# A change to a kernel

A Trainium2 kernel in raw Bass. Each change is traced through the code before it is run; then its result is given, and at the end why.

## The kernel

This version passes the check below. Parts that the changes do not touch are left out, as marked.

~~~python
import math
from contextlib import ExitStack
import concourse.bass as bass
from concourse import mybir
F32 = mybir.dt.float32
I32 = mybir.dt.int32
BF16 = mybir.dt.bfloat16
ALU = mybir.AluOpType
ACT = mybir.ActivationFunctionType
AX = mybir.AxisListType
P = 128
NEG = -9.0e15
# ... lines 13 to 25 left out
SORTED = 48
# ... lines 27 to 31 left out
    def sb(name, shape, dt=F32):
        return ctx.enter_context(nc.sbuf_tensor(name, shape, dt))
    def ps(name, shape, dt=F32):
        return ctx.enter_context(nc.psum_tensor(name, shape, dt))
    def sem(name):
        return ctx.enter_context(nc.semaphore(name))
# ... lines 38 to 55 left out
def segment_tops(eng, src, width, cand, seg, begun=0):
# ... lines 57 to 70 left out
class Search:
# ... lines 72 to 77 left out
        self.width = width
# ... lines 79 to 132 left out
    def begin(self, eng, tiles=2):
# ... lines 134 to 138 left out
        last, tau = self.sorted[:, :, SORTED - 1], self.sorted[:, :, SORTED]
# ... lines 140 to 165 left out
    def solve_halving(self, eng, cand, halvings, low_bits=LOW_BITS, first_step=FIRST_STEP):
# ... lines 167 to 170 left out
        width = cand[0].shape[1]
# ... lines 172 to 234 left out
    def end(self, eng, both_ways, tiles=2, spills=False):
# ... lines 236 to 283 left out
        eng.tensor_scalar(all_of("scale"), all_of(strict), 2.0 ** -24, 1.0 - 2.0 ** -24, ALU.mult, ALU.add)
# ... lines 285 to 364 left out
        eng.tensor_scalar(one("scale"), one("strict"), 2.0 ** -24, 1.0 - 2.0 ** -24, ALU.mult, ALU.add)
# ... lines 366 to 396 left out
        eng.match_replace(out=self.work[:, :], in_to_replace=self.hits[:, k, 8 * n:8 * n + 8], in_values=src,
                          imm_value=BIG_E)
    def drop_ties(self, eng, k):
        eng.match_replace(out=self.work[:, ::-1], in_to_replace=self.drops[:, k, :], in_values=self.work[:, ::-1],
                          imm_value=-1.0)
# ... lines 402 to 405 left out
    def select(self, eng, k, e_pad, kind, flag, regs, both_ways, found=False, late=None):
# ... lines 407 to 465 left out
def layer0(nc, d, dims, H, ident):
    N, NP, T = dims
    PAIRS = T // 2
    CH = 512
    SEGS = [-(-NP // g) for g in SEG]
    NC = -(-NP // CH)
# ... lines 472 to 479 left out
    with ExitStack() as ctx:
        sb, ps, sem = scope(nc, ctx)
# ... lines 482 to 485 left out
        adj = [sb(f"adj{i}", [P, NP]) for i in range(2)]
# ... lines 487 to 491 left out
        rowmax, negmax, total, kept = (
# ... lines 493 to 497 left out
        UT = sb("UT", [P, 2, 2, P])
        qs = [sb(f"qs{i}", [P, P]) for i in range(2)]
        gate, pool_gate = sb("gate", [P, 1]), sb("pool_gate", [P, 1])
# ... lines 501 to 506 left out
        tr = [ps(f"tr{i}", [P, CH]) for i in range(2)]
# ... lines 508 to 525 left out
        adj_loaded = [sem(f"l0_adj_loaded{i}") for i in range(2)]
# ... lines 527 to 534 left out
        tr_ready = sem("l0_tr_ready")
# ... lines 536 to 556 left out
        def seq(step, p, slot):
            return (p + step * PAIRS) * 2 + slot
        def over_pairs(eng, pair, tail=1):
# ... lines 560 to 580 left out
        def over_pairs_with_rows(eng, pair, ahead=1):
# ... lines 582 to 591 left out
        def chunk(step, p, slot, c):
            base = PROJ + step * T * NC
            if step == 0 and at(p, 0):
                base = FIRST_PROJ
            if step == 1 and at(p, 0):
                return base + (slot * WHOLE + c if c < WHOLE else 2 * WHOLE + slot)
            return base + (p * 2 + slot) * NC + c
        def bank(step, p, slot, c):
            return chunk(step, p if isinstance(p, int) else 2, slot, c) % 2
        with nc.Block() as block:
            @block.sync
            def _(eng):
                for h in half_of:
                    eng.dma_start(W3T[:, h], d["W3T"]).then_inc(xt_loaded, 16)
                eng.dma_start(XT[:, :], d["x_t"]).then_inc(xt_loaded, 16)
                eng.dma_start(W1T[:, :], d["W1T"]).then_inc(in_loaded, 16)
                for h in half_of:
                    eng.dma_start(W2T[:, h], d["W2T"]).then_inc(in_loaded, 16)
                eng.dma_start(XR[0][:, :, 0:P], d["x_rows"]).then_inc(rows_loaded, 16)
                eng.dma_start(H[:, :, :], d["x_rows"]).then_inc(rows_loaded, 16)
                eng.dma_start(UT[:, 0, :, :], d["U1T"]).then_inc(rows_loaded, 16)
                eng.dma_start(UT[:, 1, :, :], d["U2T"]).then_inc(rows_loaded, 16)
                for hop in range(2):
                    with eng.Fori(0, PAIRS) as q:
                        for k in range(2):
                            eng.wait_ge(adj_free, seq(hop, q, k) + 1)
                            eng.dma_start(adj[k][:, :], d["adjT"][bass.ds((q * 2 + k) * P, P), :]).then_inc(adj_loaded[k], 16)
                eng.wait_ge(addedA, 2 * PAIRS)
                eng.wait_ge(addedR, UNITS)
            @block.gpsimd
            def _(eng):
# ... lines 623 to 731 left out
            def _(eng):
# ... lines 733 to 735 left out
                for step in range(2):
# ... lines 737 to 760 left out
                    def logits(p, k):
                        for c in range(NC):
                            logit(p, k, c)
                    def rows_of(u, hop, k):
# ... lines 765 to 770 left out
                        for j in range(T):
                            mm = eng.matmul(accR[:, :], adj[k][:, j * P:(j + 1) * P], xf[:, j, :],
# ... lines 773 to 779 left out
                    def turn_rows(u, s):
                        eng.wait_ge(rowR_ready, u * 2 + 2)
                        for k in range(2):
                            mm = eng.transpose(xt[:, k, :], rawR[s][k][:, 0:P], ident[:, :])
                        mm.then_inc(xtR_ready, 1)
                    def update_rows(u, hop):
                        eng.wait_ge(xTR_ready, u + 1)
                        for k in range(2):
                            mm = eng.matmul(zp[:, k, :], xT[:, k, :], UT[:, 0, hop, :], start=True, stop=True)
                        mm.then_inc(zR_ready, 1)
                    def turn_flags(p):
                        eng.wait_ge(flags_ready, turn_of(step, p) + 1)
                        eng.wait_ge(rowA_ready, seq(step, p, 0) + 1)
                        for k in range(1 if at(p, PAIRS) else 2):
                            mm = eng.transpose(flagT[:, k, :], find.flags[:, k:k + 1], ident[:, :])
                        if step == 1 and not at(p, PAIRS):
                            eng.matmul(slots, ones, find.counts[:, 1, :], start=True, stop=False)
                            mm = eng.matmul(slots, upto, find.counts[:, 0, :], start=False, stop=True)
                        mm.then_inc(flagT_ready, 1)
# ... lines 799 to 805 left out
                    def take_rows(p):
                        eng.wait_ge(slots_ready, p + 1)
                        for k in range(2):
                            mm = eng.matmul(taken, hot[k],
                                            XR[1][:, bass.ds(p * 2 + k, 1), :].rearrange("p a n -> p (a n)"),
                                            start=False, stop=at(p, PAIRS - 1) and k == 1)
                        mm.then_inc(taken_ready, 1)
                    def project_taken():
# ... lines 814 to 816 left out
                        eng.transpose(xt[:, 0, :], taken_rows[:, 0:P], ident[:, :]).then_inc(taken_turned, 1)
# ... lines 818 to 821 left out
                    def update_taken():
                        eng.wait_ge(rowA_ready, seq(step, PAIRS, 0) + 2)
                        eng.transpose(xt[:, 0, :], rowA[0][:, :], ident[:, :]).then_inc(xtA_ready, 1)
                        eng.wait_ge(xTA_ready, turn_of(step, PAIRS) + 1)
                        eng.matmul(zp[:, 0, :], xT[:, 0, :], UT[:, 1, step, :], start=True, stop=True).then_inc(zA_ready, 1)
                    def place_taken():
                        eng.wait_ge(home_ready, 1)
                        eng.wait_ge(lg_free, 2 + chunk(step, PAIRS, 0, NC - 1) + 1)
                        eng.wait_ge(wT_ready, (seq(step, PAIRS, 0) + 1) * NC)
                        eng.wait_ge(zsA_ready, turn_of(step, PAIRS) + 2)
                        for c in range(NC):
                            if c >= 4:
                                eng.wait_ge(placed_read, c - 3)
                            for t in range(c * 4, min(c * 4 + 4, T)):
                                mm = eng.matmul(place_banks[c % 4][:, (t % 4) * P:(t % 4 + 1) * P],
                                                home[:, t * P:(t + 1) * P], zsA[:, 0, :], start=True, stop=True)
                            mm.then_inc(placed, 1)
                    def attend_part(p, b, k, c):
# ... lines 840 to 842 left out
                        if c < NC:
                            sl = cols(c)
                            for j in range(sl.start // P, sl.stop // P):
                                o = j * P - sl.start
                                mm = eng.transpose(tr[(k * NC + c) % 2][:, o:o + P],
                                                   e[b][k][:, j * P:(j + 1) * P], ident[:, :])
                            mm.then_inc(tr_ready, 1)
                        if c > 0:
# ... lines 851 to 854 left out
                            for j in range(sl.start // P, sl.stop // P):
                                o = j * P - sl.start
                                mm = eng.matmul(accA[:, :], wT[(k * NC + c - 1) % 2][:, o:o + P], xa[:, j, 0:P],
                                                start=(j == 0), stop=(j == T - 1))
                            if c == NC:
                                mm.then_inc(accA_ready, 1)
                                eng.drain()
                                eng.sem_inc(wT_free, 1)
                            else:
                                mm.then_inc(wT_free, 1)
# ... lines 865 to 867 left out
                    def turn_attended(p):
                        eng.wait_ge(rowA_ready, seq(step, p, 1) + 2)
                        eng.wait_ge(zsA_ready, turn_of(step, p) + 1)
                        for k in range(2):
                            mm = eng.transpose(xt[:, k, :], rowA[k][:, :], ident[:, :])
                        mm.then_inc(xtA_ready, 1)
                    def update(p):
                        eng.wait_ge(xTA_ready, turn_of(step, p) + 1)
                        for k in range(2):
                            mm = eng.matmul(zp[:, k, :], xT[:, k, :], UT[:, 1, step, :], start=True, stop=True)
                        if step == 1:
                            mm.then_inc(zA_ready, 1)
# ... lines 880 to 967 left out
                    if step == 0:
# ... lines 969 to 981 left out
                        for c in range(1, NC):
                            eng.wait_ge(lg_free, 2 + chunk(0, 0, 1, NC - 1) + c + 1)
# ... lines 984 to 1011 left out
            def _(eng):
# ... lines 1013 to 1016 left out
                for step in range(2):
# ... lines 1018 to 1022 left out
                    def copy_logit_of(st, p, b, k, c):
                        sl = cols(c, N)
                        eng.wait_ge(lg_ready, chunk(st, p, k, c) + 1)
# ... lines 1026 to 1047 left out
                    def exps(p, b, k):
                        eng.wait_ge(negmax_ready, seq(step, p, k) + 1)
# ... lines 1050 to 1062 left out
                    def copy_rows_of(u, s, hop, k):
# ... lines 1064 to 1068 left out
                        else:
                            eng.activation(rawR[s][k][:, 0:P], accR[:, 0:P], ACT.Copy,
                                           scale=inv_sums[:, bass.ds((u - PAIRS) * 2 + k, 1)])\
# ... lines 1072 to 1085 left out
                    def copy_weights(p, k, c):
                        n = seq(step, p, k) * NC + c
                        sl = cols(c)
                        eng.wait_ge(tr_ready, n + 1)
# ... lines 1090 to 1093 left out
                    def copy_row(p, b, k):
                        if k == 0:
                            eng.wait_ge(addedA, turn_of(step, p))
                        eng.wait_ge(accA_ready, seq(step, p, k) + 1)
# ... lines 1098 to 1139 left out
                    def copy_taken():
# ... lines 1141 to 1147 left out
                        eng.wait_ge(qs_free, seq(step, PAIRS, 0) + 1)
# ... lines 1149 to 1238 left out
            def _(eng):
                flag = eng.alloc_register("round_flag")
# ... lines 1241 to 1251 left out
                for step in range(2):
                    def tops(p, b, k, begun=0):
                        eng.wait_ge(lg_free, 2 + chunk(step, p, k, NC - 1) + 1)
# ... lines 1255 to 1259 left out
                        eng.tensor_scalar(negmax[k], rowmax[k], -1.0, None, ALU.mult).then_inc(negmax_ready, 1)
# ... lines 1261 to 1349 left out
                    def find_homes():
# ... lines 1351 to 1359 left out
                        eng.wait_ge(tr_ready, seq(step, PAIRS - 1, 0) * NC)
# ... lines 1361 to 1365 left out
                    def taken_batch():
                        eng.wait_ge(lg_free, 2 + chunk(step, PAIRS, 0, NC - 1) + 1)
# ... lines 1368 to 1372 left out
                        eng.tensor_scalar(negmax[0], rowmax[0], -1.0, None, ALU.mult).then_inc(negmax_ready, 1)
# ... lines 1374 to 1400 left out
                    else:
                        ready = WHOLE * CH
                        for k in range(2):
                            eng.wait_ge(lg_free, 2 + chunk(1, 0, k, WHOLE - 1) + 1)
# ... lines 1405 to 1414 left out
def normalize_and_sum(nc, d, dims, H, ident, diag, epm, negs, first_adj, first_adj_loaded):
    N, NP, T = dims
    HEADS = 3
    BUFS = 4
    HALF = T // 2
    NC = -(-T // 4)
    with ExitStack() as ctx:
        sb, ps, sem = scope(nc, ctx)
# ... lines 1423 to 1430 left out
        adj = [sb(f"g_adj{i}", [P, NP]) for i in range(BUFS)]
        pos = [sb(f"pos{i}", [P, NP], BF16) for i in range(2)]
        neg = [sb(f"neg{i}", [P, NP], BF16) for i in range(2)]
        dblock = [sb(f"dblock{i}", [P, P]) for i in range(2)]
        dsum = [sb(f"dsum{i}", [P, 1]) for i in range(2)]
        WT = sb("gat_WT_s", [P, HEADS, P])
# ... lines 1437 to 1453 left out
        adj_loaded = [sem(f"g_adj_loaded{i}") for i in range(BUFS)]
# ... lines 1455 to 1459 left out
        diag_ready, mask_ready = sem("g_diag_ready"), sem("g_mask_ready")
# ... lines 1461 to 1476 left out
        with nc.Block() as block:
            @block.sync
            def _(eng):
                eng.dma_start(X[:, :, :], d["x_rows"]).then_inc(x_loaded, 16)
                eng.dma_start(shift[:, :], d["ln_b"].partition_broadcast(P)).then_inc(x_loaded, 16)
                eng.dma_start(gain[:, :], d["ln_g"].partition_broadcast(P)).then_inc(x_loaded, 16)
                eng.dma_start(WT[:, :, :], d["gat_WT"]).then_inc(loaded, 16)
                eng.dma_start(av[:, :, :], d["gat_a"]).then_inc(loaded, 16)
                def load(r, q):
                    t = r * BUFS + q
                    eng.wait_ge(adj_free, t + 1)
                    eng.dma_start(adj[q][:, :], d["adjT"][bass.ds(t * P, P), :]).then_inc(adj_loaded[q], 16)
                over_tiles(eng, load)
                eng.dma_start(first_adj[:, :], d["adj"][0:P, :]).then_inc(first_adj_loaded, 16)
                eng.wait_ge(hT_ready, NC)
                eng.dma_start(d["hT"], hT[:, :]).then_inc(stored, 16)
                most = NP - 2 * P
                eng.wait_ge(sums_copied, T)
                eng.dma_start(d["nsT"][:, 0:most], nsT[:, 0:most]).then_inc(stored, 16)
                eng.wait_ge(sums_copied, T + 2)
                eng.dma_start(d["nsT"][:, most:NP], nsT[:, most:NP]).then_inc(stored, 16)
                eng.wait_ge(stored, 48)
            @block.gpsimd
            def _(eng):
                eng.wait_ge(x_loaded, 48)
                for i in range(2):
                    eng.tensor_tensor(X[:, half(i), :], X[:, half(i), :],
                                      shift[:, :].unsqueeze(1).to_broadcast([P, HALF, P]), ALU.add)
                    eng.drain()
                    eng.sem_inc(x_shifted, 1)
            @block.tensor
            def _(eng):
# ... lines 1509 to 1511 left out
                for h in range(HEADS):
                    mm = eng.matmul(vp[:, h, :], WT[:, h, :], av[:, h, :], start=True, stop=True)
                mm.then_inc(v_summed, 1)
                for c in range(NC):
# ... lines 1516 to 1518 left out
                    for j in tiles_of(group(c)):
                        mm = eng.transpose(tp[c % 2][:, (j % 4) * P:(j % 4 + 1) * P], H[:, j, :], ident[:, :])
                    mm.then_inc(hT_turned, 1)
                def support(r, q):
# ... lines 1523 to 1525 left out
                    for j in range(T):
                        mm = eng.matmul(sp[k][:, :], H[:, j, :], adj[q][:, j * P:(j + 1) * P],
                                        start=(j == 0), stop=(j == T - 1))
                def project():
                    eng.wait_ge(hT_ready, NC)
                    eng.wait_ge(v_ready, 1)
                    for j in range(T):
                        mm = eng.matmul(yp[:, j, :], hT[:, j * P:(j + 1) * P],
                                        V[:, :, :].rearrange("p a b -> p (a b)"), start=True, stop=True)
                    mm.then_inc(y_summed, 1)
                def tile(r, q):
                    t, k = r * BUFS + q, q % 2
                    first = isinstance(r, int) and t == 0
# ... lines 1539 to 1543 left out
                    eng.wait_ge(mask_ready, t + 1)
# ... lines 1545 to 1554 left out
            def _(eng):
                eng.sem_inc(sums_copied, 2)
                def squares(n, i):
                    eng.wait_ge(mean_ready, 2 * n + i + 1)
                    for t in tiles_of(half(i)):
                        eng.activation(sq[:, t, :], H[:, t, :], ACT.Square, bias=negmean[:, t:t + 1],
                                       accum_out=var[:, t:t + 1])
                    eng.drain()
                    eng.sem_inc(squared, 1)
                def root(n, i):
                    eng.wait_ge(var_ready, 2 * n + i + 1)
                    eng.activation(var[:, half(i)], var[:, half(i)], ACT.Sqrt).then_inc(std_ready, 1)
                squares(0, 0)
                root(0, 0)
                squares(0, 1)
                root(0, 1)
                squares(1, 0)
                root(1, 0)
                squares(1, 1)
                root(1, 1)
                for c in range(NC):
                    n = min(512, NP - c * 512)
                    eng.wait_ge(hT_turned, c + 1)
                    eng.activation(hT[:, c * 512:c * 512 + n], tp[c % 2][:, 0:n], ACT.Copy).then_inc(hT_ready, 1)
                def copy_sums(r, q):
                    t, k = r * BUFS + q, q % 2
                    eng.wait_ge(sums_ready, t + 1)
                    eng.activation(nsT[:, bass.ds(t * P, P)], sp[k][:, :], ACT.Copy)
                    eng.activation(raw[:, bass.ds(t, 1), :], ep[k][:, :].unsqueeze(1), ACT.Copy)
                    eng.drain()
                    eng.sem_inc(sums_copied, 1)
                over_tiles(eng, copy_sums)
            @block.vector
            def _(eng):
# ... lines 1589 to 1599 left out
                def clear_diagonal(r, q):
                    t, k = r * BUFS + q, q % 2
                    eng.wait_ge(adj_loaded[q], (r + 1) * 16)
                    block_ = adj[q][:, bass.ds(t * P, P)]
                    eng.tensor_tensor(dblock[k][:, :], block_, ident[:, :], ALU.mult)
                    eng.drain()
                    eng.tensor_tensor(block_, block_, dblock[k][:, :], ALU.subtract)
                    eng.tensor_reduce(dsum[k][:, :], dblock[k][:, :], AX.X, ALU.add)
                    eng.drain()
                    eng.sem_inc(diag_ready, 1)
                    eng.tensor_copy(diag[:, bass.ds(t, 1)], dsum[k][:, :])
                def masks(r, q):
                    t, k = r * BUFS + q, q % 2
                    eng.wait_ge(mask_free, t + 1)
                    eng.tensor_scalar(pos[k][:, :], adj[q][:, :], 0.0, None, ALU.is_gt)
                    eng.tensor_scalar(neg[k][:, :], adj[q][:, :], 0.0, 0.0, ALU.is_lt, ALU.add,
                                      accum_out=negs[:, bass.ds(t, 1)])
                    eng.drain()
                    eng.sem_inc(mask_ready, 1)
# ... lines 1619 to 1638 left out
                clear_diagonal(0, 0)
# ... lines 1640 to 1646 left out
                masks(0, 0)
# ... lines 1648 to 1652 left out
                eng.tensor_tensor(y1[:, :, :], y0[:, :, :], Y[:, :, 0, :], ALU.subtract)
# ... lines 1654 to 1656 left out
                eng.tensor_tensor(y0[:, :, :], y1[:, :, :], Y[:, :, 1, :], ALU.subtract)
                eng.drain()
                eng.tensor_copy(Y[:, :, 2, :], y0[:, :, :]).then_inc(y_ready, 1)
                def tile(r, q):
                    if isinstance(r, int) and r == 0 and q == 0:
                        return
                    clear_diagonal(r, q)
                    masks(r, q)
# ... lines 1665 to 1670 left out
                eng.scalar_tensor_tensor(epm[:, :, :], esum[:, :, :], 0.2, esum[:, :, :], ALU.mult, ALU.max)
def gates_and_output(ctx, nc, d, dims, H, ident, diag, room, probs, banks, gs_stored, sup_copied):
    N, NP, T = dims
    CH = 512
    NC = -(-NP // CH)
    UNITS = 2 * NC
    sem = scope(nc, ctx)[2]
    free = [room[:, room.shape[1] - 1, :]] + probs
    used = [0] * len(free)
    def sb(n, name, shape):
        first, used[n] = used[n], used[n] + math.prod(shape[1:])
        part = free[n][:, first:used[n]]
        return part if len(shape) == 2 else part.rearrange("p (a b) -> p a b", b=shape[2])
    hT = room[:, 0, :]
    support = [room[:, 1 + g, :] for g in range(2)]
    OT = room[:, 3, :]
# ... lines 1687 to 1700 left out
    weights = sem("o_weights")
# ... lines 1702 to 1710 left out
    def width(c):
        return min(CH, NP - c * CH)
    def cols(c):
        return slice(c * CH, c * CH + width(c))
# ... lines 1715 to 1718 left out
    def early_loads(eng):
        for g, name in enumerate(("edge", "node")):
            eng.dma_start(Wi[g][:, :], d[f"{name}_WihT"]).then_inc(weights, 16)
            eng.dma_start(Wh[g][:, :], d[f"{name}_WhhT"]).then_inc(weights, 16)
            eng.dma_start(b_in[g][:, :], d[f"{name}_bihT"]).then_inc(weights, 16)
            eng.dma_start(b_h[g][:, :], d[f"{name}_bhhT"]).then_inc(weights, 16)
# ... lines 1725 to 1746 left out
    def products(eng):
        eng.wait_ge(weights, 16 * 8)
        for u in range(UNITS):
            c, g, i = u // 2, u % 2, u % 2
            rp, zp, inp, hnp = (t[:, 0:width(c)] for t in sums[i])
# ... lines 1752 to 1766 left out
        for c in range(NC):
# ... lines 1768 to 1774 left out
            for t in tiles(c):
                mm = eng.transpose(rows_bank(c)[:, (t % 4) * P:(t % 4 + 1) * P], OT[:, t * P:(t + 1) * P],
                                   ident[:, :])
            mm.then_inc(turned, 1)
    def gates(eng):
        eng.wait_ge(biases_ready, 1)
        for u in range(UNITS):
            c, g, i = u // 2, u % 2, u % 2
            n = width(c)
            rp, zp, inp, hnp = sums[i]
            eng.wait_ge(r_summed, u + 1)
            eng.activation(r[i][:, 0:n], rp[:, 0:n], ACT.Sigmoid, bias=b_rz[g][:, 0:1]).then_inc(r_ready, 1)
# ... lines 1787 to 1789 left out
            eng.activation(z[i][:, 0:n], zp[:, 0:n], ACT.Sigmoid, bias=b_rz[g][:, 1:2]).then_inc(z_ready, 1)
            eng.wait_ge(arg_ready, u + 1)
            eng.activation(s[i][:, 0:n], arg[i][:, 0:n], ACT.Sigmoid, scale=2.0, bias=b_new[g][:, :])\
               .then_inc(s_ready, 1)
        for c in range(NC):
            eng.wait_ge(mean_ready, c + 1)
            for t in tiles(c):
                eng.activation(sq[:, t, :], H[:, t, :], ACT.Square, bias=negmean[:, t:t + 1],
# ... lines 1798 to 1802 left out
    def blends(eng):
        eng.wait_ge(weights, 16 * 8)
# ... lines 1805 to 1809 left out
        def candidate(u):
            c, g, i = u // 2, u % 2, u % 2
            n = width(c)
# ... lines 1813 to 1819 left out
        def blend(u):
            c, g, i = u // 2, u % 2, u % 2
            n = width(c)
# ... lines 1823 to 1864 left out
def attention_and_gates(nc, d, dims, H, ident, diag, epm, negs, first_adj, first_adj_loaded):
    N, NP, T = dims
    HEADS = 3
    PAIRS = T // 2
    NC = -(-NP // 512)
    PER_PAIR = 2 * HEADS * NC
    BANKS = 6
    RING = 6
    LEAD = BANKS - 1
    order = [(k, h) for k in range(2) for h in range(HEADS)]
    with ExitStack() as ctx:
        sb, ps, sem = scope(nc, ctx)
# ... lines 1877 to 1883 stand in the diff
        dblock = sb("a_dblock", [P, P])
        mx = [sb(f"a_mx{i}", [P, 1]) for i in range(HEADS)]
        gate = sb("a_gate", [P, 1])
        negmax = [sb(f"a_negmax{i}", [P, 1]) for i in range(HEADS)]
        den = [sb(f"a_den{i}", [P, 1]) for i in range(HEADS)]
        inv = [sb(f"a_inv{i}", [P, 1]) for i in range(HEADS)]
        rows = sb("a_rows", [P, P])
        rowsT = sb("a_rowsT", [P, HEADS, P])
        gs = [sb(f"a_gs{i}", [P, P]) for i in range(2)]
        w = {"flags": sb("a_flags", [P, 32]), "flags_t": sb("a_flags_t", [P, 32]),
             "flag_max": sb("a_flag_max", [P, 1]), "flag_int": sb("a_flag_int", [P, 1], I32)}
# ... lines 1895 to 1900 stand in the diff
        eb_turned = sem("a_eb_turned")
        eb_copied = [sem(f"a_eb_copied{i}") for i in range(2)]
        logit_ready = sem("a_logit_ready")
        exp_ready = sem("a_exp_ready")
        inv_ready = sem("a_inv_ready")
        tr_ready = sem("a_tr_ready")
        pT_ready = sem("a_pT_ready")
        pT_free = sem("a_pT_free")
        acc_ready = sem("a_acc_ready")
        rows_ready = sem("a_rows_ready")
        rt_ready = sem("a_rt_ready")
        rowsT_ready = sem("a_rowsT_ready")
# ... lines 1913 to 1918 stand in the diff
        EB_BANKS = 4
        by_engine = [-(-EB_GROUPS // 2), EB_GROUPS // 2]
        def width(c):
            return min(512, NP - c * 512)
        def blocks(c):
            return range(4 * c, min(4 * c + 4, T))
        def seq(p, n):
# ... lines 1926 to 1931 stand in the diff
                pair(p, False, False)
            pair(PAIRS - 1, False, True)
        with nc.Block() as block:
            @block.sync
            def _(eng):
                for k in range(2):
                    eng.sem_inc(gs_stored[k], 16)
                eng.dma_start(W[:, :, :], d["gat_W"]).then_inc(loaded, 16)
                eng.dma_start(adj[1][:, :], d["adj"][P:2 * P, :]).then_inc(adj_loaded[1], 16)
                for c in range(NC):
                    sl = slice(c * 512, c * 512 + width(c))
                    eng.dma_start(adjT[:, sl], d["adjT"][0:P, sl]).then_inc(adjT_loaded[c], 16)
                def store(p, k):
                    t = p * 2 + k
                    eng.wait_ge(sup_copied, t + 1)
                    eng.dma_start(d["gsT"][:, bass.ds(t * P, P)], gs[k][:, :]).then_inc(gs_stored[k], 16)
                def after(p, k, more_rows, more_turned):
                    if more_rows:
                        eng.wait_ge(logit_ready, seq(p, k * HEADS + HEADS - 1) + 1)
                        eng.dma_start(adj[k][:, :], d["adj"][bass.ds((p * 2 + k + 2) * P, P), :])\
                           .then_inc(adj_loaded[k], 16)
                    if more_turned:
                        for c in range(NC):
                            sl = slice(c * 512, c * 512 + width(c))
                            eng.wait_ge(pT_ready, chunk(p, (k * HEADS + HEADS - 1) * NC + c) + 1)
                            eng.dma_start(adjT[:, sl], d["adjT"][bass.ds((p * 2 + k + 1) * P, P), sl])\
                               .then_inc(adjT_loaded[c], 16)
                after(0, 0, True, True)
                store(0, 0)
                after(0, 1, True, True)
                with eng.Fori(1, PAIRS - 1) as p:
                    store(p - 1, 1)
                    after(p, 0, True, True)
                    store(p, 0)
                    after(p, 1, True, True)
                store(PAIRS - 2, 1)
                after(PAIRS - 1, 0, False, True)
                eng.wait_ge(logit_ready, seq(PAIRS, 0))
                early_loads(eng)
                store(PAIRS - 1, 0)
                store(PAIRS - 1, 1)
                late_load_and_stores(eng)
            @block.tensor
            def _(eng):
                for g in range(EB_GROUPS):
# ... lines 1977 to 1979 left out
                    for j in blocks(c):
                        mm = eng.transpose(tr[g % EB_BANKS][:, (j % 4) * P:(j % 4 + 1) * P],
                                           epm[:, j, h:h + 1].to_broadcast([P, P]), ident[:, :])
                    mm.then_inc(eb_turned, 1)
                for i in range(2):
                    eng.wait_ge(eb_copied[i], by_engine[i])
                eng.wait_ge(loaded, 16)
                def turn(p, g, first, last_read):
                    if g >= PER_PAIR:
                        p, g = p + 1, g - PER_PAIR
                    n, c = g // NC, g % NC
                    if c == 0:
# ... lines 1992 to 2003 stand in the diff
                    if order[n][1] == 0:
                        eng.wait_ge(sup_copied, p * 2 + order[n][0])
                    eng.wait_ge(rowsT_ready, q)
                    eng.transpose(rt, rows[:, :], ident[:, :]).then_inc(rt_ready, 1)
                def project(p, n):
                    k, h = order[n]
                    if h == HEADS - 1:
                        t = p * 2 + k
                        eng.wait_ge(rowsT_ready, seq(p, n) + 1)
                        eng.wait_ge(sup_copied, t)
                        for g in range(HEADS):
                            mm = eng.matmul(sup, W[:, g, :], rowsT[:, g, :],
                                            start=(g == 0), stop=(g == HEADS - 1))
                        mm.then_inc(sup_ready, 1)
                def pair(p, first, last):
# ... lines 2019 to 2025 stand in the diff
                        if before is not None and c == NC - 1:
                            project(*before)
                        eng.wait_ge(pT_ready, chunk(p, g) + 1)
                        if c == 0 and before is not None:
                            eng.wait_ge(rows_ready, seq(p, n))
                        for j in blocks(c):
                            mm = eng.matmul(acc[:, :], pT[g % RING][:, (j % 4) * P:(j % 4 + 1) * P],
                                            H[:, j, :], start=(j == 0), stop=(j == T - 1))
                        mm.then_inc(acc_ready if c == NC - 1 else pT_free, 1)
                for g in range(LEAD):
                    turn(0, g, True, False)
                over_pairs(eng, pair)
                turn_rows(PAIRS - 1, len(order) - 1)
                project(PAIRS - 1, len(order) - 1)
                products(eng)
            @block.scalar
            def _(eng):
                for g in range(0, EB_GROUPS, 2):
                    h, c = g // NC, g % NC
                    eng.wait_ge(eb_turned, g + 1)
                    eng.activation(EB[:, h, c * 512:c * 512 + width(c)], tr[g % EB_BANKS][:, 0:width(c)], ACT.Copy)\
                       .then_inc(eb_copied[0], 1)
                def exp(p, n):
                    if n >= len(order):
                        p, n = p + 1, n - len(order)
                    h = order[n][1]
                    eng.wait_ge(logit_ready, seq(p, n) + 1)
                    eng.activation(prob[h][:, :], prob[h][:, :], ACT.Exp, bias=negmax[h][:, :],
# ... lines 2054 to 2059 stand in the diff
                    eng.activation(rows[:, :], acc[:, :], ACT.Copy, scale=inv[order[n][1]][:, :])\
                       .then_inc(rows_ready, 1)
                def copy_turned(p, n):
                    k, h = order[n]
                    t = p * 2 + k
                    eng.wait_ge(rt_ready, seq(p, n) + 1)
                    if h == 0:
                        eng.wait_ge(sup_ready, t)
                    eng.activation(rowsT[:, h, :], rt, ACT.Copy).then_inc(rowsT_ready, 1)
                    if h == HEADS - 1:
                        eng.wait_ge(sup_ready, t + 1)
                        eng.wait_ge(gs_stored[k], 16 * (p + 1))
                        eng.activation(gs[k][:, :], sup, ACT.Copy, scale=1.0 / HEADS)
                        eng.drain()
                        eng.sem_inc(sup_copied, 1)
                def pair(p, first, last):
                    for n in range(len(order)):
# ... lines 2077 to 2082 stand in the diff
                            copy_turned(*before)
                exp(0, 0)
                exp(0, 1)
                over_pairs(eng, pair)
# ... lines 2087 to 2097 stand in the diff
                load_flag(eng, w, flag, regs)
                for g in range(1, EB_GROUPS, 2):
                    h, c = g // NC, g % NC
                    eng.wait_ge(eb_turned, g + 1)
                    eng.tensor_copy(EB[:, h, c * 512:c * 512 + width(c)], tr[g % EB_BANKS][:, 0:width(c)])\
                       .then_inc(eb_copied[1], 1)
                eng.drain()
                eng.wait_ge(eb_copied[0], by_engine[0])
                def spread_minus():
                    quarters = [slice(q, q + 32) for q in range(0, P, 32)]
                    for h in range(HEADS):
                        with eng.Fori(0, T) as t:
                            eng.tensor_copy(dblock[:, 0:32], epm[:, bass.ds(t, 1), HEADS + h].to_broadcast([P, 32]))
                            eng.drain()
                            eng.transpose(dblock[:, 32:64], dblock[:, 0:32])
                            eng.drain()
                            for n, own in enumerate(quarters):
# ... lines 2115 to 2141 stand in the diff
                        eng.wait_ge(tr_ready, (seq(p, n) - 2) * NC)
                    eng.memset(gate[:, :], 0.0)
                    eng.tensor_tensor_reduce(prob[h][:, :], adj[k][:, :], EB[:, h, :], 1.0, -3.0e38,
# ... lines 2145 to 2160 stand in the diff
                        if not (first and g < RING):
                            eng.wait_ge(pT_free, chunk(p, g) - RING + 1)
                        eng.tensor_tensor(pT[g % RING][:, 0:width(c)], tr[g % BANKS][:, 0:width(c)],
                                          adjT[:, c * 512:c * 512 + width(c)], ALU.mult).then_inc(pT_ready, 1)
                def inverse(p, n):
                    eng.wait_ge(exp_ready, seq(p, n) + 1)
                    if not (isinstance(p, int) and p == 0 and n < HEADS):
                        eng.wait_ge(rows_ready, seq(p, n) - HEADS + 1)
                    eng.reciprocal(inv[order[n][1]][:, :], den[order[n][1]][:, :]).then_inc(inv_ready, 1)
# ... lines 2170 to 2180 stand in the diff
    N, NP, T = dims
    with ExitStack() as ctx:
        sb, ps, sem = scope(nc, ctx)
        H = sb("H", [P, T, P])
        ident = sb("ident", [P, P])
        layer0(nc, d, dims, H, ident)
        diag = sb("diag", [P, T])
        epm = sb("epm", [P, T, 6])
        negs = sb("negs", [P, T])
        first_adj, first_adj_loaded = sb("first_adj", [P, NP]), sem("first_adj_loaded")
        normalize_and_sum(nc, d, dims, H, ident, diag, epm, negs, first_adj, first_adj_loaded)
        attention_and_gates(nc, d, dims, H, ident, diag, epm, negs, first_adj, first_adj_loaded)
def kernel(x, adj, L0_gnn_W1, L0_gnn_W2, L0_gnn_W3, L0_gnn_U1, L0_gnn_U2, L0_gnn_ln_g, L0_gnn_ln_b,
# ... lines 2194 to 2200 left out
    T = -(-N // P)
    T += T % 2
    NP = T * P
    rows = np.concatenate([x] + [x[-1:]] * (NP - N), axis=0)
    adj_rows = np.zeros((NP, NP), adj.dtype)
    adj_rows[:N, :N] = adj
    arrays = {
        "x_rows": rows,
        "x_t": c(rows.T),
        "adj": adj_rows,
        "adjT": c(adj_rows.reshape(T, P, T, P).transpose(0, 3, 2, 1)).reshape(NP, NP),
# ... lines 2212 to 2226 left out
    d["hT"] = nc.dram_tensor("hT_scratch", (P, NP), F32, kind="Internal").ap()
# ... lines 2228 to 2232 left out
~~~

## The check

Each version is built for the chip and then run in the instruction-level simulator with its race detector on. The run must end, and the outputs must be finite and agree with the reference within bounds. A version can fail by a data race, a semaphore race, a deadlock, NaN or inf, wrong values, a read of memory that it has not written, or a refusal by the build. The simulator fills memory that was never written with NaN and refuses most reads of bytes that still belong to an earlier tile.

## Change 1, to the kernel above

~~~diff
--- before.py
+++ after.py
@@ -1877,7 +1877,15 @@
         EB = sb("EB", [P, 2 * HEADS, NP])
         adj = [first_adj, sb("a_adj1", [P, NP])]
         adjT = sb("a_adjT", [P, NP])
-        negmask = sb("negmask", [P, NP], mybir.dt.uint8)
+        negmask = [sb(f"negmask{k}", [P, NP], mybir.dt.uint8) for k in range(2)]
+        straight = [sb(f"a_straight{i}", [P, 512]) for i in range(2)]
+        straight_minus = [sb(f"a_straight_minus{i}", [P, 512]) for i in range(2)]
+        mask_gate = sb("a_mask_gate", [P, 1])
+        straight_gate = [sb(f"a_straight_gate{i}", [P, 1]) for i in range(2)]
+        neg_epm = sb("a_neg_epm", [P, T, 6])
+        is_own = sb("a_is_own", [P, T + 3])
+        own_part = sb("a_own_part", [P, 4, P])
+        straight_mask = sb("a_straight_mask", [P, 512], mybir.dt.uint8)
         prob = [sb(f"prob{i}", [P, NP]) for i in range(HEADS)]
         pT = [sb(f"pT{i}", [P, 512]) for i in range(RING)]
         W = sb("gat_W_s", [P, HEADS, P])
@@ -1895,6 +1903,8 @@
         tr = [ps(f"a_tr{i}", [P, 512]) for i in range(BANKS)]
         acc_bank, small_bank = ps("a_acc", [P, 512]), ps("a_small", [P, 512])
         acc, rt, sup = acc_bank[:, 0:P], small_bank[:, 0:P], small_bank[:, P:2 * P]
+        def max_of_row(n):
+            return tr[(n * NC + STRAIGHT) % BANKS][:, 0:P]
         loaded = sem("a_loaded")
         adj_loaded = [first_adj_loaded, sem("a_adj_loaded1")]
         adjT_loaded = [sem(f"a_adjT_loaded{c}") for c in range(NC)]
@@ -1913,6 +1923,9 @@
         sup_ready = sem("a_sup_ready")
         sup_copied = sem("a_sup_copied")
         gs_stored = [sem(f"a_gs_stored{i}") for i in range(2)]
+        diagonal_cleared = sem("a_diagonal_cleared")
+        raw_read, mask_ready = sem("a_raw_read"), sem("a_mask_ready")
+        max_spread, straight_ready = sem("a_max_spread"), sem("a_straight_ready")
         early_loads, late_load_and_stores, products, gates, blends = gates_and_output(
             ctx, nc, d, dims, H, ident, diag, EB, [t[:, :] for t in prob], tr + [acc_bank, small_bank], gs_stored, sup_copied)
         EB_GROUPS = HEADS * NC
@@ -1926,6 +1939,8 @@
             return p * 2 * HEADS + n
         def chunk(p, g):
             return p * PER_PAIR + g
+        STRAIGHT = LEAD
+        assert len(blocks(STRAIGHT)) == 4
         def over_pairs(eng, pair):
             pair(0, True, False)
             with eng.Fori(1, PAIRS - 1) as p:
@@ -1992,12 +2007,17 @@
                         eng.wait_ge(exp_ready, seq(p, n) + 1)
                     if not (first and g < BANKS):
                         eng.wait_ge(pT_ready, chunk(p, g) - BANKS + 1)
+                    if c == STRAIGHT:
+                        eng.wait_ge(logit_ready, seq(p, n) + 1)
+                        eng.transpose(max_of_row(n), mx[order[n][1]][:, 0:1].to_broadcast([P, P]), ident[:, :])\
+                           .then_inc(max_spread, 1)
+                        return
                     for j in blocks(c):
                         mm = eng.transpose(tr[g % BANKS][:, (j % 4) * P:(j % 4 + 1) * P],
                                            prob[order[n][1]][:, j * P:(j + 1) * P], ident[:, :])
                         if last_read and j == 4 * c and len(blocks(c)) > 1:
                             mm.then_inc(pT_free, 1)
-                    mm.then_inc(tr_ready, 1)
+                    mm.then_inc(tr_ready, 2 if c == STRAIGHT - 1 else 1)
                 def turn_rows(p, n):
                     q = seq(p, n)
                     eng.wait_ge(rows_ready, q + 1)
@@ -2019,7 +2039,7 @@
                     for g in range(PER_PAIR):
                         n, c = g // NC, g % NC
                         if g + LEAD < PER_PAIR or not last:
-                            turn(p, g + LEAD, first and g + LEAD < PER_PAIR, c == 0 and not (first and g == 0))
+                            turn(p, g + LEAD, first and g + LEAD < PER_PAIR, c == 1 and not (first and g == 1))
                         before = None if first and n == 0 else (p, n - 1) if n else (p - 1, len(order) - 1)
                         if before is not None and c == 3:
                             turn_rows(*before)
@@ -2054,6 +2074,21 @@
                                    accum_out=den[h][:, :])
                     eng.drain()
                     eng.sem_inc(exp_ready, 1)
+                def exp_straight(p, n):
+                    h = order[n][1]
+                    q = seq(p, n)
+                    eng.wait_ge(max_spread, q + 1)
+                    if not (isinstance(q, int) and q < 2):
+                        eng.wait_ge(pT_ready, (q - 1) * NC)
+                    for to, e in ((straight, h), (straight_minus, HEADS + h)):
+                        for j in blocks(STRAIGHT):
+                            eng.activation(to[n % 2][:, (j % 4) * P:(j % 4 + 1) * P], max_of_row(n), ACT.Relu,
+                                           bias=neg_epm[:, j, e:e + 1])
+                    eng.drain()
+                    for to in (straight, straight_minus):
+                        eng.activation(to[n % 2][:, :], to[n % 2][:, :], ACT.Exp, scale=-1.0)
+                    eng.drain()
+                    eng.sem_inc(straight_ready, 1)
                 def copy_rows(p, n):
                     eng.wait_ge(acc_ready, seq(p, n) + 1)
                     eng.wait_ge(inv_ready, seq(p, n) + 1)
@@ -2077,6 +2112,7 @@
                         before = None if first and n == 0 else (p, n - 1) if n else (p - 1, len(order) - 1)
                         if before is not None:
                             copy_rows(*before)
+                        exp_straight(p, n)
                         if n + 2 < len(order) or not last:
                             exp(p, n + 2)
                         if before is not None:
@@ -2087,11 +2123,46 @@
                 copy_rows(PAIRS - 1, len(order) - 1)
                 copy_turned(PAIRS - 1, len(order) - 1)
                 gates(eng)
+            @block.gpsimd
+            def _(eng):
+                def masks(p, k):
+                    eng.wait_ge(raw_read, p * 2 + k)
+                    eng.tensor_tensor(mask_gate[:, :], ident[:, 0:1], ident[:, 0:1], ALU.add)
+                    eng.tensor_scalar(adj[k][:, :], adj[k][:, :], 0.0, NEG, ALU.is_le, ALU.mult)
+                    eng.drain()
+                    eng.sem_inc(mask_ready, 1)
+                def clear_diagonal(p, k):
+                    t = p * 2 + k
+                    eng.wait_ge(adjT_loaded[STRAIGHT], (t + 1) * 16)
+                    eng.tensor_tensor(mask_gate[:, :], ident[:, 0:1], ident[:, 0:1], ALU.add)
+                    own_block = is_own[:, bass.ds(T - 1 - t, 4)].unsqueeze(2).to_broadcast([P, 4, P])
+                    eng.tensor_tensor(own_part[:, :, :], ident[:, :].unsqueeze(1).to_broadcast([P, 4, P]), own_block,
+                                      ALU.mult)
+                    eng.drain()
+                    eng.tensor_tensor(own_part[:, :, :], own_columns, own_part[:, :, :], ALU.mult)
+                    eng.drain()
+                    eng.tensor_tensor(own_columns, own_columns, own_part[:, :, :], ALU.subtract)
+                    eng.drain()
+                    eng.sem_inc(diagonal_cleared, 1)
+                own_columns = adjT[:, STRAIGHT * 512:STRAIGHT * 512 + 512].rearrange("p (a n) -> p a n", a=4)
+                eng.memset(is_own[:, :], 0.0)
+                eng.drain()
+                eng.memset(is_own[:, T - 1 - 4 * STRAIGHT:T - 4 * STRAIGHT], 1.0)
+                eng.drain()
+                clear_diagonal(0, 0)
+                masks(0, 1)
+                clear_diagonal(0, 1)
+                with eng.Fori(1, PAIRS) as p:
+                    masks(p, 0)
+                    clear_diagonal(p, 0)
+                    masks(p, 1)
+                    clear_diagonal(p, 1)
             @block.vector
             def _(eng):
                 flag = eng.alloc_register("negative_flag")
                 regs = [eng.alloc_register(f"neg_group{q}") for q in range(4)]
                 eng.memset(w["flags"][:, :], 0.0)
+                eng.tensor_scalar(neg_epm[:, :, :], epm[:, :, :], -1.0, None, ALU.mult)
                 eng.drain()
                 eng.tensor_reduce(w["flags"][:, 0:1], negs[:, :], AX.X, ALU.max)
                 spread_flags(eng, [w])
@@ -2115,27 +2186,31 @@
                                 for to in quarters:
                                     eng.tensor_copy(EB[to, HEADS + h, bass.ds(t * P + 32 * n, 32)], dblock[own, 32:64])
                             eng.drain()
+                def read_raw(p, k):
+                    block_ = adj[k][:, bass.ds((p * 2 + k) * P, P)]
+                    eng.tensor_tensor(dblock[:, :], block_, ident[:, :], ALU.mult)
+                    eng.drain()
+                    eng.tensor_tensor(block_, block_, dblock[:, :], ALU.subtract)
+                    eng.drain()
+                    eng.tensor_scalar(negmask[k][:, :], adj[k][:, :], 0.0, None, ALU.is_lt)
+                    eng.drain()
                 def masks(p, k):
-                    eng.wait_ge(adj_loaded[k], (p + 1) * 16)
+                    block_ = adj[k][:, bass.ds((p * 2 + k) * P, P)]
+                    if isinstance(p, int) and p == 0 and k == 0:
+                        eng.tensor_scalar(adj[k][:, :], adj[k][:, :], 0.0, NEG, ALU.is_le, ALU.mult)
+                        eng.drain()
+                    else:
+                        eng.wait_ge(mask_ready, p * 2 + k)
                     eng.memset(gate[:, :], 0.0)
-                    block_ = adj[k][:, bass.ds((p * 2 + k) * P, P)]
-                    with eng.If(eng.snap(flag) > 0):
-                        if isinstance(p, int) and p == 0 and k == 0:
-                            spread_minus()
-                        eng.tensor_tensor(dblock[:, :], block_, ident[:, :], ALU.mult)
-                        eng.drain()
-                        eng.tensor_tensor(block_, block_, dblock[:, :], ALU.subtract)
-                        eng.drain()
-                        eng.tensor_scalar(negmask[:, :], adj[k][:, :], 0.0, None, ALU.is_lt)
-                        eng.drain()
-                    eng.tensor_scalar(adj[k][:, :], adj[k][:, :], 0.0, NEG, ALU.is_le, ALU.mult)
-                    eng.drain()
                     eng.scalar_tensor_tensor(block_, ident[:, :], NEG, block_, ALU.mult, ALU.min)
                     eng.drain()
-                def logits(p, n, early):
+                def logits(p, n, early, more):
                     if n >= len(order):
                         p, n = p + 1, n - len(order)
                     k, h = order[n]
+                    following = ((p, 1) if k == 0 else (p + 1, 0)) if h == 1 and more else None
+                    if following is not None:
+                        eng.wait_ge(adj_loaded[following[1]], (following[0] + 1) * 16)
                     if h == 0:
                         masks(p, k)
                     if not early:
@@ -2145,16 +2220,42 @@
                                              ALU.add, ALU.max, mx[h][:, :])
                     eng.drain()
                     with eng.If(eng.snap(flag) > 0):
-                        eng.copy_predicated(prob[h][:, :], negmask[:, :], EB[:, HEADS + h, :])
+                        eng.copy_predicated(prob[h][:, :], negmask[k][:, :], EB[:, HEADS + h, :])
                         eng.drain()
                         eng.tensor_reduce(mx[h][:, :], prob[h][:, :], AX.X, ALU.max)
                         eng.drain()
+                        if following is not None:
+                            read_raw(*following)
+                    if following is not None:
+                        eng.sem_inc(raw_read, 1)
                     eng.tensor_scalar(negmax[h][:, :], mx[h][:, :], -1.0, None, ALU.mult)\
                        .then_inc(logit_ready, 1)
+                def weigh_straight(p, n, ring_free, c):
+                    k, h = order[n]
+                    g = n * NC + c
+                    values = straight[n % 2][:, 0:width(c)]
+                    weights = adjT[:, c * 512:c * 512 + width(c)]
+                    eng.wait_ge(straight_ready, seq(p, n) + 1)
+                    if h == 0:
+                        eng.wait_ge(diagonal_cleared, p * 2 + k + 1)
+                    if not ring_free:
+                        eng.wait_ge(pT_free, chunk(p, g) - RING + 1)
+                    eng.memset(straight_gate[n % 2][:, :], 0.0)
+                    with eng.If(eng.snap(flag) > 0):
+                        eng.tensor_scalar(straight_mask[:, 0:width(c)], weights, 0.0, None, ALU.is_lt)
+                        eng.drain()
+                        eng.copy_predicated(values, straight_mask[:, 0:width(c)],
+                                            straight_minus[n % 2][:, 0:width(c)])
+                        eng.drain()
+                    eng.tensor_tensor(pT[g % RING][:, 0:width(c)], values, weights, ALU.mult)\
+                       .then_inc(pT_ready, 1)
                 def weigh(p, n, first):
                     k, h = order[n]
                     for c in range(NC):
                         g = n * NC + c
+                        if c == STRAIGHT:
+                            weigh_straight(p, n, first and g < RING, c)
+                            continue
                         eng.wait_ge(tr_ready, chunk(p, g) + 1)
                         if h == 0:
                             eng.wait_ge(adjT_loaded[c], (p * 2 + k + 1) * 16)
@@ -2170,11 +2271,16 @@
                 def pair(p, first, last):
                     for n in range(len(order)):
                         if n + 2 < len(order) or not last:
-                            logits(p, n + 2, first and n == 0)
+                            logits(p, n + 2, first and n == 0, not (last and n >= HEADS - 1))
                         inverse(p, n)
                         weigh(p, n, first)
-                logits(0, 0, True)
-                logits(0, 1, True)
+                eng.wait_ge(adj_loaded[0], 16)
+                eng.memset(gate[:, :], 0.0)
+                with eng.If(eng.snap(flag) > 0):
+                    spread_minus()
+                    read_raw(0, 0)
+                logits(0, 0, True, True)
+                logits(0, 1, True, True)
                 over_pairs(eng, pair)
                 blends(eng)
 def program(nc, d, dims):
~~~

### Trace

1. Hunks in order.
- Buffers: `negmask` becomes two. New: `straight`, `straight_minus`, two gates, `neg_epm`, `is_own`, `own_part`, `straight_mask`.
- `max_of_row(n)` aliases a `tr` bank. Five semaphores are new: `diagonal_cleared`, `raw_read`, `mask_ready`, `max_spread`, `straight_ready`.
- `STRAIGHT = LEAD` = 5, with an assert.
- PE: chunk 5 is one transpose of `mx`; chunk 4 raises `tr_ready` by 2; the make-up `pT_free` moves from c == 0 to c == 1.
- ACT: `exp_straight`.
- Pool: a new block edits `adj` and `adjT` chunk 5.
- DVE: `neg_epm`, `read_raw`, `masks`, `logits`, `weigh_straight`, start-up.

2. Shapes. N is not printed. The assert needs T >= 24. The final `most = NP - 2 * P` with the last two tiles apart suggests T = 26, NC = 7, NP = 3328. Bytes per partition: EB 79872, `adj` 26624, `adjT` 13312, `prob` 39936, H 13312, `negmask` 6656, `pT` 12288, `straight` and `straight_minus` 8192. That is 200192. `own_part` 2048, `straight_mask` 512, `neg_epm` and `epm` 1248, `is_own` 116, `diag` and `negs` 208, W 1536, `rows` 512, `rowsT` 1536, `gs` 1024, `dblock` 512, `ident` 512, flags 256 add 9520: 209712, plus small columns. The Trainium skill's SBUF page gives about 208 KiB usable. It fits under that T; any unlisted tensor in left-out lines could matter.

3. Does `tr_ready` still count right? For a sequence with base b: c=0..3 reach b+4; c=4 gives b+6; c=5 gives nothing; c=6 gives b+7. DVE waits b+5 for c=4, met only by that +2, and b+7 for c=6. The reuse wait `(seq(p, n) - 2) * NC` is still met only by a c=6 transpose. Chunk 5 reads no `prob`. Consistent.

4. Does the moved `pT_free` starve or over-release? The last chunk of each sequence raises `acc_ready` instead. At consumer c=0 the turned chunk is c=5, which returns early, so the make-up sits at c=1, turned chunk c=6 with blocks 24, 25, length 2. Sequence 1: before consuming chunk 7 the count is 6; after it, 7; the make-up gives 8; after chunk 8, 9. DVE chunk 12 needs 12-6+1 = 7, met after chunk 7. Chunk 13 needs 8, met by the make-up, whose turn waits `pT_ready` >= 13-5 = 8, chunk 7 ready. No cycle, and a count never exceeds chunks consumed, since the PSUM and TensorE pages state that matmuls complete in order. Last pair, n=5: g=36, g+5=41 < 42, still turned.

5. PSUM bank of the row maximum: `(n * NC + STRAIGHT) % BANKS` equals g % 6 for chunk 5, and PER_PAIR = 42 is a multiple of 6. PE writes bank 5 first at g=5. The next writer of that bank, g=11, waits `pT_ready` >= 6, raised by `weigh_straight` of chunk 5, which waited for `straight_ready` after ACT's reads. No collision. `products` also follows the last `pT_ready` wait.

6. Is `mx[h]` overwritten while PE reads it? `logits` of q+3 follows `weigh` of q on DVE, and that waited `straight_ready` q+1, which follows `max_spread`. Closed. PE's first read waits `logit_ready`, raised after a drain behind `mx`.

7. `straight[n % 2]`: ACT rewriting at q waits `pT_ready` >= (q-1)*NC, so sequence q-2 is wholly weighed: q=2 waits 7, q=6 waits 35. Six sequences per pair keep parity. ACT drains between Relu and Exp and before the increment. Does this order deadlock ACT? Iteration n: `copy_rows(n-1)` needs only consumption of n-1; `exp_straight(n)` needs the chunk-5 turn, made at consumer c=0, before PE's `rows_ready` wait; `exp(n+2)` needs `logits(n+2)`, ahead of `weigh(n)`. PE's c=3 and c=6 waits for rows come after and are served. No cycle.

8. Values: `relu(mx - e)` then `exp(-x)` gives exp(e - mx) for a connected column, since there e <= mx. Elsewhere the value is at most 1 and is multiplied by weight 0. A row fully masked has mx near -9e15: Relu 0, exp 1, product 0; finite. Negative weights take `straight_minus`, chosen by sign, with `mx` recomputed under the flag. The transposed layout has columns on partitions, so the bias `neg_epm[:, j, e]` is per column and the free axis carries the row maximum. Right.

9. The diagonal was formerly killed through `prob`. Now Pool clears it. `is_own` has its one at T-21; the slice begins at T-1-t, so a = t-20: t=20 gives 0, t=23 gives 3, t=0 none. The slice ends at T+3-t <= T+3. In bounds. Pool drains between dependent operations. Multiplying and subtracting leaves zeros on the diagonal exactly. `adjT_loaded[5]` gates it with (t+1)*16; DVE waits `diagonal_cleared` 2p+k+1 at h == 0. The reload waits `pT_ready` of h=2's chunk, after DVE, hence after Pool.

10. `adj` handover. Increments of `raw_read` come at h == 1: (0,1), (1,0), (1,1)..., matching waits 1, 2, 3. DVE first waits `adj_loaded`, so Pool's in-place `is_le` write follows the DMA and `read_raw`. DVE `masks` waits `mask_ready` = 2p+k. The last increment is for (PAIRS-1, 1), made in the previous pair; `not (last and n >= HEADS - 1)` blocks the one past the end.

11. Can the earlier `adj_loaded` wait hang? (1,0) is requested in `logits(0,4)`, iteration 2; its DMA waits `logit_ready` 3, raised in iteration 0. In pair p the sync queue first passes `store(p-1, 1)`, needing `sup_copied` 2p, produced around n=0 whose chunks were weighed before iteration 2. (p+1,1) is requested in iteration 5; sync needs `store(p, 0)`, produced around n=3. Pool's own order: `masks(p+1,0)` stands behind `clear_diagonal(p,1)`, whose load needs only n=2 weighed; DVE wants it at iteration 4. `masks(p,1)` stands behind `clear_diagonal(p,0)`, whose load needs pair p-1 weighed; wanted at iteration 1. All clear.

12. `negmask[k]`: written by `read_raw` at h == 1 of the other tile, read by `copy_predicated` for its own three heads on DVE, drained. `dblock` is shared by `spread_minus` and `read_raw` in order; the last copies drain. `neg_epm` is drained before anything reaches ACT through `logit_ready`. First tile: `read_raw(0,0)` runs before the `is_le` write, in order.

13. Legality: Pool touches SBUF only; DVE copies within equal partitions; PSUM is written by PE and read by ACT as fp32. `T - 1 - t` with a loop value inside `bass.ds` and a compute increment of 2 are builder matters not shown.

14. Weighing: no ordering or value fault follows from the printed lines. The riskiest access is Pool's in-place rewrite of `adjT` chunk 5 beside DVE's multiply, closed by `eng.wait_ge(diagonal_cleared, p * 2 + k + 1)` and, for the reload, by the sync queue's `pT_ready` wait. Remaining doubt is space and builder acceptance. The forecast is a pass.

Verdict before the run: it passes the check (chance of passing: 80 in 100).

### Result

The version passed the check.

## Why change 1 passed

A near version produced NaN or inf:

~~~text
NonfiniteError: dt.float32@a_tr5_set:[[512, 128], [1, 128]]_acted has 1207 nonfinite elements, 7.366943359375%
~~~

From that version to this one (the hunks that bear on the fault; 3 others are left out):

~~~diff
--- before.py
+++ after.py
@@ -1882,4 +1882,6 @@
         straight_minus = [sb(f"a_straight_minus{i}", [P, 512]) for i in range(2)]
         mask_gate = sb("a_mask_gate", [P, 1])
+        straight_gate = [sb(f"a_straight_gate{i}", [P, 1]) for i in range(2)]
+        neg_epm = sb("a_neg_epm", [P, T, 6])
         is_own = sb("a_is_own", [P, T + 3])
         own_part = sb("a_own_part", [P, 4, P])
@@ -2008,6 +2010,6 @@
                     if c == STRAIGHT:
                         eng.wait_ge(logit_ready, seq(p, n) + 1)
-                        eng.transpose(negmax_of_row(n), negmax[order[n][1]][:, 0:1].to_broadcast([P, P]), ident[:, :])\
-                           .then_inc(negmax_spread, 1)
+                        eng.transpose(max_of_row(n), mx[order[n][1]][:, 0:1].to_broadcast([P, P]), ident[:, :])\
+                           .then_inc(max_spread, 1)
                         return
                     for j in blocks(c):
@@ -2076,11 +2078,14 @@
                     h = order[n][1]
                     q = seq(p, n)
-                    eng.wait_ge(negmax_spread, q + 1)
+                    eng.wait_ge(max_spread, q + 1)
                     if not (isinstance(q, int) and q < 2):
                         eng.wait_ge(pT_ready, (q - 1) * NC)
                     for to, e in ((straight, h), (straight_minus, HEADS + h)):
                         for j in blocks(STRAIGHT):
-                            eng.activation(to[n % 2][:, (j % 4) * P:(j % 4 + 1) * P], negmax_of_row(n), ACT.Exp,
-                                           bias=epm[:, j, e:e + 1])
+                            eng.activation(to[n % 2][:, (j % 4) * P:(j % 4 + 1) * P], max_of_row(n), ACT.Relu,
+                                           bias=neg_epm[:, j, e:e + 1])
+                    eng.drain()
+                    for to in (straight, straight_minus):
+                        eng.activation(to[n % 2][:, :], to[n % 2][:, :], ACT.Exp, scale=-1.0)
                     eng.drain()
                     eng.sem_inc(straight_ready, 1)
@@ -2158,4 +2163,5 @@
                 regs = [eng.alloc_register(f"neg_group{q}") for q in range(4)]
                 eng.memset(w["flags"][:, :], 0.0)
+                eng.tensor_scalar(neg_epm[:, :, :], epm[:, :, :], -1.0, None, ALU.mult)
                 eng.drain()
                 eng.tensor_reduce(w["flags"][:, 0:1], negs[:, :], AX.X, ALU.max)
@@ -2242,5 +2248,5 @@
                                             straight_minus[n % 2][:, 0:width(c)])
                         eng.drain()
-                    eng.scalar_tensor_tensor(pT[g % RING][:, 0:width(c)], values, 1.0, weights, ALU.min, ALU.mult)\
+                    eng.tensor_tensor(pT[g % RING][:, 0:width(c)], values, weights, ALU.mult)\
                        .then_inc(pT_ready, 1)
                 def weigh(p, n, first):
~~~

The easiest place to break is an unconnected column, where the score may lie far above the row maximum, which covers connected columns only. `exp_straight` computes `ACT.Relu` of `max_of_row(n)` plus `neg_epm`, that is max(mx - e, 0), then `ACT.Exp` with `scale=-1.0`. The exponent is never positive, so every value is at most 1. A connected column has e <= mx, so its weight is the true exp(e - mx). An unconnected one, whatever its value, is multiplied by 0 from `adjT`.

The near version ran `ACT.Exp` directly on the spread `negmax` with `bias=epm[:, j, e:e + 1]`, giving exp(e - mx). Where e exceeds mx by enough, fp32 overflows to inf. Its `ALU.min` with 1.0 stood later, on DVE, too late for the finiteness check. The message names `a_tr5_set`, 128 by 128, `_acted`: the ACT result read from PSUM bank 5, where `(n * NC + STRAIGHT) % BANKS` puts sequence 0. The 1207 elements fit such overflow; that these are the unconnected pairs is likely, not printed.

The deciding rule, that the result of an ACT instruction must itself be finite, comes from the message and the stated check. Pool's edits of `adj` and `adjT` are ordered by `raw_read`, `mask_ready` and `diagonal_cleared`.

On a chip. No chip run of this version is shown, and a pass in the simulator leaves that open.

The trace in hindsight. Step 8 decided it: Relu bounds each unconnected value by 1, and its product with 0 stays finite.

Step 2 is false in "add 9520: 209712": its listed items add to 10020, so the total is 210212, still below about 212,800. T = 26 was a guess from `most = NP - 2 * P`.

Step 13 is false in "DVE copies within equal partitions": `spread_minus`, moved by this change, copies `dblock[own, 32:64]` into `EB[to, ...]` for every quarter.

The counts of steps 3, 4, 5, 7, 9 and 11 hold when recounted with NC = 7. The pass settles the doubts on space, the `bass.ds(T - 1 - t, 4)` slice and the increment of 2.

To carry over. When a masked softmax is recomputed without its mask, check that the exponent is bounded before the Exp, because a clamp or a zero weight applied afterwards does not keep the intermediate finite.
